# Mamba selective-scan block followed by a top-two mixture of experts

A Trainium2 kernel in raw Bass, and a series of changes to it. Each change is traced through the code, then its result is given.

Each of the five engines runs its own instruction stream over `over_batches`. Iteration `it` prepares batch `it + 1` (`ahead`), scans batch `it` (`scan`), routes and starts the experts of batch `it - 1` (`post`), and finishes batch `it - 2` (`late`). The sync queue loads inputs, spreads `delta` and `du` into eight-slot rings and makes copies such as `x1e`. TensorE fills PSUM tiles, ScalarE evaluates the activations, VectorE runs the scans, norms and routing, and Pool does a few multiplies. Buffers such as `sp1`, `delta`, `x1e` and `xo` exist once and are reused for every batch. Only semaphores order the engines, and each wait count that belongs to a batch is a fixed number of increments per batch times the batch index plus an offset.

## The inputs

The reference program's inputs, by name, type and shape:

~~~text
L0_attn_x: float32 [8, 512, 128]
L0_attn_ln_g: float32 [128]
L0_attn_ln_b: float32 [128]
L0_attn_W_in: float32 [128, 512]
L0_attn_conv_w: float32 [256, 1, 4]
L0_attn_conv_b: float32 [256]
L0_attn_W_xp: float32 [256, 40]
L0_attn_W_dt: float32 [8, 256]
L0_attn_dt_bias: float32 [256]
L0_attn_A_log: float32 [256, 16]
L0_attn_D_skip: float32 [256]
L0_attn_W_out: float32 [256, 128]
L0_ffn_W_router: float32 [128, 8]
L0_ffn_b_router: float32 [8]
L0_ffn_W1: float32 [8, 128, 512]
L0_ffn_b1: float32 [8, 512]
L0_ffn_W2: float32 [8, 512, 128]
L0_ffn_b2: float32 [8, 128]
~~~

## The kernel

This version passes the check below.

~~~python
from contextlib import ExitStack
import concourse.bass as bass
from concourse import mybir
F32 = mybir.dt.float32
U32 = mybir.dt.uint32
I32 = mybir.dt.int32
ALU = mybir.AluOpType
ACT = mybir.ActivationFunctionType
AX = mybir.AxisListType
P = 128
EPS = 1e-5
L1P_A, L1P_K, L1P_KB = 0.24810788804420705, 0.3753309023989405, 0.19728378793895784
L1P_D, L1P_E = 0.25123911755073414, 0.9514290285127261
EXP_LN_TABLES = "natural_log_exp_and_others"
def reach(eng, *waits):
    for sem, count in waits:
        if not (isinstance(count, int) and count <= 0):
            eng.wait_ge(sem, count)
def mamba_moe_kernel(nc, x, ln_g, ln_b, W_in, conv_w, conv_b, W_xp, W_dt, dt_bias, A_log, D_skip,
                     W_out, W_router, b_router, W1, b1, W2, b2, out):
    NBATCH, T, D = x.shape
    DI = D_skip.shape[0]
    NST = A_log.shape[1]
    TAPS = conv_w.shape[2]
    RANK = W_dt.shape[0]
    E, _, DF = W1.shape
    assert D == P and T == 512 and DI == 2 * P and E == 8 and P % NST == 0
    NT = T // P
    NH = DI // P
    CG = P // NST
    NG = DI // CG
    NP = NG // 2
    GQ = 32 // CG
    FC = DF // P
    UN = E * FC
    LAG = 5
    RING, PRE = 8, 4
    SS = NG
    NEW0 = 10
    SPLIT = 24
    RT = 10
    NPA, NPC = 10, 5
    ctx = ExitStack()
    with ctx:
        def sb(name, shape, dt=F32):
            return ctx.enter_context(nc.sbuf_tensor(name, shape, dt))
        def ps(name, shape):
            return ctx.enter_context(nc.psum_tensor(name, shape, F32))
        def sem(name):
            return ctx.enter_context(nc.semaphore(name))
        NROW = NG + UN + 3 * NH + 2
        rows = sb("rows", [P, P])
        cols = sb("cols", [P, NROW])
        Amat = sb("Amat", [P, NG])
        win = sb("win", [P, 2 * DI])
        cwb = sb("cwb", [P, DI * TAPS])
        wconv = sb("wconv", [P, TAPS, DI])
        wxp = sb("wxp", [P, NH, RANK + 2 * NST])
        wbc = sb("wbc", [P, NH, 2, P])
        wdt = sb("wdt", [RANK, DI])
        wout = sb("wout", [P, NH, D])
        wrt = sb("wrt", [P, E])
        brb = sb("brb", [P, E])
        w1 = sb("w1", [P, E, DF])
        w2 = sb("w2", [P, E, FC, D])
        b2s = sb("b2s", [E, D])
        ident = sb("ident", [P, P])
        sel = sb("sel", [P, GQ, 32])
        iota_i = sb("iota_i", [P, E], I32)
        iota_f = sb("iota_f", [P, E])
        B1C = NG
        CBC, DTC, DSC, GC, BC = (B1C + UN + k for k in (0, NH, 2 * NH, 3 * NH, 3 * NH + 1))
        xa = sb("xa", [P, NT, D])
        xha = sb("xha", [P, NT, D])
        xn = sb("xn", [P, NT, D])
        xnT = sb("xnT", [P, TAPS - 1 + T])
        uza = sb("uza", [P, 2 * NH, T])
        bca = sb("bca", [P, 2, T])
        dtlo = sb("dtlo", [RANK, T])
        delta = sb("delta", [P, NH, T])
        du = sb("du", [P, NH, T])
        st = sb("st", [P, NT, 6])
        mv = sb("mv", [P, NT, 2])
        rs = sb("rs", [P, NT])
        rq = sb("rq", [P, 2, NT])
        rs2 = sb("rs2", [P, NT])
        bcc = sb("bcc", [P, 2, T])
        dring = sb("dring", [P, RING, 2, T])
        uring = sb("uring", [P, RING, 2, T])
        uzc = sb("uzc", [P, 2 * NH, T])
        xc = sb("xc", [P, NT, D])
        xhc = sb("xhc", [P, NT, D])
        yg = sb("yg", [P, NH, T])
        r1 = sb("r1", [P, NT, D])
        x1 = sb("x1", [P, NT, D])
        xfT = sb("xfT", [P, T])
        stc = sb("stc", [P, NT, 6])
        mvc = sb("mvc", [P, NT, 2])
        rsc = sb("rsc", [P, NT])
        sto = sb("sto", [P, NT, 6])
        mvo = sb("mvo", [P, NT, 2])
        rso = sb("rso", [P, NT])
        fence = sb("fence", [P, 1])
        csts = sb("csts", [P, 4])
        sp1 = sb("sp1", [P, NH, T])
        sp2 = sb("sp2", [P, NH, T])
        lg = sb("lg", [P, NT, E])
        mx = sb("mx", [P, NT, E])
        ix = sb("ix", [P, NT, E], U32)
        ixf = sb("ixf", [P, NT, 2])
        m1 = sb("m1", [P, NT, E])
        m2 = sb("m2", [P, NT, E])
        ex = sb("ex", [P, NT, E])
        sm = sb("sm", [P, NT])
        wr = sb("wr", [P, NT, E])
        wrT = sb("wrT", [E, T])
        hb = sb("hb", [P, 2, FC, T])
        acc = sb("acc", [P, NT, D])
        x1e = sb("x1e", [P, NT, D])
        xo = sb("xo", [P, NT, D])
        ypsum = ps("ypsum", [P, NH, T])
        hpsum = ps("hpsum", [P, 2, T])
        opsum = ps("opsum", [P, 2, T])
        work = ps("work", [P, 2, T])
        rows_loaded, proj_loaded, ffn_loaded = sem("rows_loaded"), sem("proj_loaded"), sem("ffn_loaded")
        const_made, cols_turned, cols_copied, a_exp = (sem("const_made"), sem("cols_turned"),
                                                       sem("cols_copied"), sem("a_exp"))
        a_made, w_folded, pads_made = sem("a_made"), sem("w_folded"), sem("pads_made")
        x_loaded, x_copied, uz_copied = sem("x_loaded"), sem("x_copied"), sem("uz_copied")
        b_copied, c_copied, x1_copied = sem("b_copied"), sem("c_copied"), sem("x1_copied")
        out_stored = sem("out_stored")
        delta_spread = [sem(f"delta_spread{r}") for r in range(RING)]
        du_spread = [sem(f"du_spread{r}") for r in range(RING)]
        norm_a, xh_ready = sem("norm_a"), sem("xh_ready")
        db_done, scan_done, y_skip = sem("db_done"), sem("scan_done"), sem("y_skip")
        norm_c, r1_ready, x1_ready, xf_ready = (sem("norm_c"), sem("r1_ready"), sem("x1_ready"),
                                                sem("xf_ready"))
        route, w_ready, b2_added = sem("route"), sem("w_ready"), sem("b2_added")
        acc_done, norm_o, out_ready = sem("acc_done"), sem("norm_o"), sem("out_ready")
        rs_ready, rsc_ready, rso_ready = sem("rs_ready"), sem("rsc_ready"), sem("rso_ready")
        xn_ready, pa_read, silu_done = sem("xn_ready"), sem("pa_read"), sem("silu_done")
        lp_ready = sem("lp_ready")
        soft, exp_done = sem("soft"), sem("exp_done")
        xfT_ready, route_exp, wrT_ready = sem("xfT_ready"), sem("route_exp"), sem("wrT_ready")
        relu_done = sem("relu_done")
        hc_done, delta_ready, du_ready, gated = (sem("hc_done"), sem("delta_ready"), sem("du_ready"),
                                                 sem("gated"))
        summed, pa_filled, pc_filled = sem("summed"), sem("pa_filled"), sem("pc_filled")
        h_filled, o_filled = sem("h_filled"), sem("o_filled")
        def over_batches(eng, iteration):
            def flags(it):
                return dict(ahead=it + 1 < NBATCH, scan=0 <= it < NBATCH, post=0 <= it - 1 < NBATCH,
                            late=0 <= it - 2 < NBATCH)
            for it in (-1, 0, 1):
                iteration(it, **flags(it))
            with eng.Fori(2, NBATCH - 1) as it:
                iteration(it, ahead=True, scan=True, post=True, late=True)
            for it in (NBATCH - 1, NBATCH, NBATCH + 1):
                iteration(it, **flags(it))
        def new_units(s):
            n = s - NEW0
            return [2 * n, 2 * n + 1] if 0 <= n < 2 else [n + 2] if n >= 2 else []
        def old_units(s):
            cut = [24, 26, 28, 29, 31, 33, 35, 37]
            return list(range(cut[s], cut[s + 1])) if s + 1 < len(cut) else []
        assert SS - NEW0 + 2 == SPLIT and UN + LAG == 37
        block = ctx.enter_context(nc.Block())
        @block.sync
        def _(sp):
            sp.dma_start(rows[0:NG, :], A_log.rearrange("(g c) n -> g (c n)", c=CG)).then_inc(rows_loaded, 16)
            sp.dma_start(rows[B1C:B1C + UN, :], b1.rearrange("e (f p) -> (e f) p", p=P)).then_inc(rows_loaded, 16)
            for at, v in ((CBC, conv_b), (DTC, dt_bias), (DSC, D_skip), (GC, ln_g), (BC, ln_b)):
                k = v.shape[0] // P
                sp.dma_start(rows[at:at + k, :], v.rearrange("(h p) -> h p", p=P)).then_inc(rows_loaded, 16)
            sp.dma_start(xa[:, :, :], x[0].rearrange("(i p) d -> p i d", p=P)).then_inc(x_loaded, 16)
            sp.dma_start(win[:, :], W_in).then_inc(proj_loaded, 16)
            sp.dma_start(cwb[:, :], conv_w.rearrange("c a k -> (c a k)").partition_broadcast(P)).then_inc(proj_loaded, 16)
            sp.dma_start(wxp[:, :, :], W_xp.rearrange("(h p) n -> p h n", p=P)).then_inc(proj_loaded, 16)
            sp.dma_start(wdt[:, :], W_dt).then_inc(proj_loaded, 16)
            sp.dma_start(wout[:, :, :], W_out.rearrange("(h p) n -> p h n", p=P)).then_inc(ffn_loaded, 16)
            sp.dma_start(wrt[:, :], W_router).then_inc(ffn_loaded, 16)
            sp.dma_start(brb[:, :], b_router.partition_broadcast(P)).then_inc(ffn_loaded, 16)
            sp.dma_start(b2s[:, :], b2).then_inc(ffn_loaded, 16)
            for e in range(E):
                sp.dma_start(w1[:, e, :], W1[e]).then_inc(ffn_loaded, 16)
                sp.dma_start(w2[:, e, :, :], W2[e].rearrange("(f p) n -> p f n", p=P)).then_inc(ffn_loaded, 16)
            def spread(it, j):
                pair = NP * it + j
                if j == 0:
                    sp.wait_ge(du_ready, it + 1)
                reach(sp, (summed, pair - RING + 1))
                for i in range(2):
                    g = 2 * j + i
                    c0 = (g * CG) % P
                    for src, ring, n, loaded in ((delta, dring, RING, delta_spread), (du, uring, RING, du_spread)):
                        rowsrc = src[c0:c0 + CG, g * CG // P, :].unsqueeze(1).broadcast_to([CG, NST, T])
                        sp.dma_start(ring[:, j % n, i, :], rowsrc).then_inc(loaded[j % n], 16)
            def iteration(it, ahead, scan, post, late):
                if scan:
                    reach(sp, (db_done, NP * it))
                    sp.dma_start(bcc[:, 0, :], bca[:, 0, :]).then_inc(b_copied, 16)
                    reach(sp, (hc_done, NP * it))
                    sp.dma_start(bcc[:, 1, :], bca[:, 1, :]).then_inc(c_copied, 16)
                    spread(it, 4)
                    spread(it, 5)
                    reach(sp, (gated, NH * it))
                    sp.dma_start(uzc[:, :, :], uza[:, :, :]).then_inc(uz_copied, 16)
                    reach(sp, (x1_ready, it))
                    sp.dma_start(xc[:, :, :], xa[:, :, :]).then_inc(x_copied, 16)
                    sp.dma_start(xhc[:, :, :], xha[:, :, :]).then_inc(x_copied, 16)
                if ahead and not (isinstance(it, int) and it < 0):
                    sp.wait_ge(x_copied, 32 * (it + 1))
                    sp.dma_start(xa[:, :, :], x[bass.ds(it + 1, 1)].rearrange("a (i p) d -> p (a i) d", p=P)
                                 ).then_inc(x_loaded, 16)
                if scan:
                    for j in range(6, 11):
                        spread(it, j)
                if post:
                    reach(sp, (out_ready, it - 1), (x1_ready, it))
                    sp.dma_start(x1e[:, :, :], x1[:, :, :]).then_inc(x1_copied, 16)
                if late:
                    sp.wait_ge(out_ready, it - 1)
                    sp.dma_start(out[bass.ds(it - 2, 1)].rearrange("a (i p) d -> p (a i) d", p=P), xo[:, :, :]
                                 ).then_inc(out_stored, 16)
                if scan:
                    for j in range(11, NP):
                        spread(it, j)
                if ahead:
                    for j in range(PRE):
                        spread(it + 1, j)
            over_batches(sp, iteration)
            sp.wait_ge(out_stored, 16 * NBATCH)
        @block.gpsimd
        def _(pool):
            pool.memset(ident[:, :], 0.0).then_inc(const_made, 1)
            pool.memset(sel[:, :, :], 1.0).then_inc(const_made, 1)
            pool.iota(iota_i[:, :], [[1, E]], base=0, channel_multiplier=0).then_inc(const_made, 1)
            pool.wait_ge(const_made, 3)
            pool.affine_select(out=ident[:, :], in_=ident[:, :], compare_op=ALU.not_equal, fill=1.0, base=0,
                               pattern=[[-1, P]], channel_multiplier=1).then_inc(const_made, 1)
            pool.affine_select(out=sel[:, :, :], in_=sel[:, :, :], compare_op=ALU.is_ge, fill=0.0, base=0,
                               pattern=[[P, GQ], [-NST, 32]], channel_multiplier=1).then_inc(const_made, 1)
            pool.wait_ge(const_made, 5)
            pool.affine_select(out=sel[:, :, :], in_=sel[:, :, :], compare_op=ALU.is_ge, fill=0.0, base=NST - 1,
                               pattern=[[-P, GQ], [NST, 32]], channel_multiplier=-1).then_inc(const_made, 1)
            def states_to_output(it, j):
                if j == 0:
                    pool.wait_ge(c_copied, 16 * (it + 1))
                pool.wait_ge(scan_done, NP * it + j + 1)
                h = uring[:, j % RING, :, :]
                c = bcc[:, 1, :].unsqueeze(1).broadcast_to([P, 2, T])
                pool.tensor_tensor(h, h, c, ALU.mult).then_inc(hc_done, 1)
            def gate(b, h):
                pool.wait_ge(y_skip, NH * b + h + 1)
                pool.tensor_tensor(yg[:, h, :], yg[:, h, :], uzc[:, NH + h, :], ALU.mult).then_inc(gated, 1)
            def steps_of_time(b):
                pool.wait_ge(delta_ready, b + 1)
                pool.wait_ge(silu_done, b + 1)
                pool.tensor_tensor(du[:, :, :], delta[:, :, :], uza[:, 0:NH, :], ALU.mult).then_inc(du_ready, 1)
            def iteration(it, ahead, scan, post, late):
                for s in range(SS):
                    if s == 0 and post:
                        states_to_output(it - 1, NP - 1)
                    if s == 3 and post:
                        gate(it - 1, 1)
                    if s >= 2 and s % 2 == 0 and scan:
                        states_to_output(it, s // 2 - 1)
                    if s == 20 and scan:
                        gate(it, 0)
                    if s == 27 and ahead:
                        steps_of_time(it + 1)
            over_batches(pool, iteration)
        @block.scalar
        def _(act):
            act.preload_act_table_set(EXP_LN_TABLES)
            act.wait_ge(cols_turned, 1)
            act.activation(cols[:, :], work[:, 0, 0:NROW], ACT.Copy).then_inc(cols_copied, 1)
            act.wait_ge(cols_copied, 1)
            act.activation(Amat[:, :], cols[:, 0:NG], ACT.Exp).then_inc(a_exp, 1)
            def decay(it, g):
                j, i = g // 2, g % 2
                if isinstance(it, int) and it == 0 and g == 0:
                    act.wait_ge(a_made, 1)
                if i == 0:
                    act.wait_ge(delta_spread[j % RING], 32 * ((NP // RING) * it + j // RING + 1))
                act.activation(dring[:, j % RING, i, :], dring[:, j % RING, i, :], ACT.Exp,
                               scale=Amat[:, g:g + 1]).then_inc(exp_done, 1)
            def read_proj(b, k, outs):
                act.wait_ge(pa_filled, NPA * b + k + 1)
                for n, (o, i, f, kw) in enumerate(outs):
                    last = act.activation(o, i, f, **kw)
                last.then_inc(pa_read, 1)
                return last
            def relu(b, u):
                e, f = u // FC, u % FC
                act.wait_ge(h_filled, UN * b + u + 1)
                if f == 0:
                    reach(act, (o_filled, UN * b + FC * (e - 1)))
                act.activation(hb[:, e % 2, f, :], hpsum[:, u % 2, :], ACT.Relu,
                               bias=cols[:, B1C + u:B1C + u + 1]).then_inc(relu_done, 1)
            def inverse_deviation(dst, var, ready, count):
                act.activation(dst[:, :], var, ACT.Ln, bias=csts[:, 0:1]).then_inc(ready, 1)
                act.wait_ge(ready, count - 1)
                act.activation(dst[:, :], dst[:, :], ACT.Exp, scale=-0.5).then_inc(ready, 1)
            def iteration(it, ahead, scan, post, late):
                for s in range(SS):
                    if scan and s + 2 < NG:
                        decay(it, s + 2)
                    if ahead and s + 2 >= NG:
                        decay(it + 1, s + 2 - NG)
                    if late:
                        for k in old_units(s):
                            if k < UN:
                                relu(it - 2, k)
                        if s == 8:
                            act.wait_ge(norm_o, 3 * (it - 2) + 2)
                            inverse_deviation(rso, mvo[:, :, 1], rso_ready, 2 * (it - 2) + 2)
                    if post:
                        b = it - 1
                        if s in (6, 7):
                            act.wait_ge(norm_c, 5 * b + (2, 5)[s - 6])
                            inverse_deviation(rsc, mvc[:, :, 1], rsc_ready, 4 * b + (2, 4)[s - 6])
                        if s == 9:
                            act.wait_ge(pc_filled, NPC * b + 2)
                            act.activation(xfT[:, :], work[:, 1, :], ACT.Copy).then_inc(xfT_ready, 1)
                        for k in new_units(s):
                            relu(b, k)
                        if s == 11:
                            act.wait_ge(route, RT * b + 3)
                            act.activation(ex[:, :, :], ex[:, :, :], ACT.Exp).then_inc(route_exp, 1)
                        if s == 12:
                            act.wait_ge(pc_filled, NPC * b + 4)
                            act.activation(wrT[:, :], work[0:E, 1, :], ACT.Copy).then_inc(wrT_ready, 1)
                    if ahead:
                        b = it + 1
                        if s == 10:
                            if isinstance(it, int) and it < 0:
                                act.wait_ge(pads_made, 1)
                            act.wait_ge(norm_a, 4 * b + 2)
                            inverse_deviation(rs, mv[:, :, 1], rs_ready, 4 * b + 2)
                        if s == 11:
                            act.wait_ge(norm_a, 4 * b + 4)
                            inverse_deviation(rs2, rq[:, 1, :], rs_ready, 4 * b + 4)
                        if s == 12:
                            act.wait_ge(rs_ready, 4 * b + 4)
                            act.wait_ge(xh_ready, b + 1)
                            for i in range(NT):
                                last = act.activation(xn[:, i, :], xha[:, i, :], ACT.Copy, scale=rs2[:, i:i + 1])
                            last.then_inc(xn_ready, 1)
                        if s == 13:
                            read_proj(b, 0, [(xnT[:, TAPS - 1:], work[:, 1, :], ACT.Identity,
                                              dict(scale=cols[:, GC:GC + 1], bias=cols[:, BC:BC + 1]))])
                        if s in (15, 16, 17, 18):
                            k = s - 15
                            if k == 0:
                                reach(act, (uz_copied, 16 * (it + 1)))
                            kw = dict(bias=cols[:, CBC + k:CBC + k + 1]) if k < NH else {}
                            read_proj(b, 1 + k, [(uza[:, k, :], work[:, k % 2, :], ACT.Identity, kw)])
                        if s == 19:
                            act.wait_ge(pa_read, NPA * b + 5)
                            act.activation(uza[:, :, :], uza[:, :, :], ACT.Silu).then_inc(silu_done, 1)
                            act.preload_act_table_set(EXP_LN_TABLES)
                        if s == 21:
                            reach(act, (b_copied, 16 * (it + 1)))
                            read_proj(b, 5, [(bca[:, 0, :], work[:, 0, :], ACT.Copy, {})])
                            reach(act, (c_copied, 16 * (it + 1)))
                            read_proj(b, 6, [(bca[:, 1, :], work[:, 1, :], ACT.Copy, {})])
                            read_proj(b, 7, [(dtlo[:, :], work[0:RANK, 0, :], ACT.Copy, {})])
                        if s == 23:
                            for r in range(RING // 2, RING):
                                reach(act, (du_spread[r], 32 * (NP // RING) * (it + 1)),
                                      (delta_spread[r], 32 * (NP // RING) * (it + 1)))
                            for h in range(NH):
                                bias = dict(bias=cols[:, DTC + h:DTC + h + 1])
                                v = work[:, 1 - h, :]
                                read_proj(b, 8 + h, [(delta[:, h, :], v, ACT.Abs, bias),
                                                     (du[:, h, :], v, ACT.Relu, bias)])
                            act.wait_ge(pa_read, NPA * b + 10)
                            act.activation(delta[:, :, :], delta[:, :, :], ACT.Exp, scale=-1.0).then_inc(soft, 1)
                            act.wait_ge(soft, 5 * b + 1)
                            act.activation(sp1[:, :, :], delta[:, :, :], ACT.Identity, bias=csts[:, 1:2]).then_inc(soft, 1)
                        if s == 25:
                            act.wait_ge(lp_ready, 4 * b + 2)
                            act.activation(delta[:, :, :], sp1[:, :, :], ACT.Square).then_inc(soft, 1)
                            act.wait_ge(soft, 5 * b + 3)
                            act.activation(sp2[:, :, :], delta[:, :, :], ACT.Square, bias=csts[:, 2:3]).then_inc(soft, 1)
                            act.wait_ge(soft, 5 * b + 4)
                            act.activation(sp2[:, :, :], sp2[:, :, :], ACT.Square, bias=csts[:, 3:4],
                                           scale=L1P_K).then_inc(soft, 1)
            over_batches(act, iteration)
        @block.tensor
        def _(pe):
            pe.wait_ge(rows_loaded, 7 * 16)
            pe.wait_ge(const_made, 6)
            pe.transpose(work[:, 0, 0:NROW], rows[0:NROW, :], ident[0:NROW, 0:NROW]).then_inc(cols_turned, 1)
            def sum_states(it, j):
                pe.wait_ge(hc_done, NP * it + j + 1)
                if 2 * j % (NG // NH) == 0:
                    h = 2 * j // (NG // NH)
                    reach(pe, (y_skip, NH * (it - 1) + h + 1))
                for i in range(2):
                    g = 2 * j + i
                    strip = 32 * ((g // GQ) % (P // 32))
                    last = pe.matmul(ypsum[strip:strip + 32, g * CG // P, :], sel[:, g % GQ, :],
                                     uring[:, j % RING, i, :], start=(g % GQ == 0), stop=(g % GQ == GQ - 1),
                                     tile_position=(0, strip))
                last.then_inc(summed, 1)
            def proj(b, k, products, prior=None):
                if prior is not None:
                    reach(pe, prior)
                pe.wait_ge(pa_read, NPA * b + max(k - 1, 1))
                for n, (o, w, r) in enumerate(products):
                    last = pe.matmul(o, w, r, start=(n == 0), stop=(n == len(products) - 1))
                last.then_inc(pa_filled, 1)
            def ffn(b, k):
                if k < UN:
                    e, f = k // FC, k % FC
                    if k == 0:
                        pe.wait_ge(xfT_ready, b + 1)
                    reach(pe, (relu_done, UN * b + k - 1))
                    pe.matmul(hpsum[:, k % 2, :], w1[:, e, f * P:(f + 1) * P], xfT[:, :],
                              start=True, stop=True).then_inc(h_filled, 1)
                if k >= LAG:
                    e, i = (k - LAG) // FC, (k - LAG) % FC
                    pe.wait_ge(relu_done, UN * b + FC * (e + 1))
                    if i == 0:
                        reach(pe, (acc_done, E * b + e - 1))
                    for f in range(FC):
                        last = pe.matmul(opsum[:, e % 2, i * P:(i + 1) * P], hb[:, e % 2, f, i * P:(i + 1) * P],
                                         w2[:, e, f, :], start=(f == 0), stop=(f == FC - 1))
                    last.then_inc(o_filled, 1)
            def iteration(it, ahead, scan, post, late):
                for s in range(SS):
                    if post and s in (0, 2):
                        sum_states(it - 1, NP - 2 + s // 2)
                    if scan and s >= 4 and s % 2 == 0:
                        sum_states(it, s // 2 - 2)
                    if late:
                        for k in old_units(s):
                            ffn(it - 2, k)
                    if post:
                        b = it - 1
                        if s == 5:
                            if isinstance(it, int) and it == 1:
                                pe.wait_ge(ffn_loaded, 16 * (4 + 2 * E))
                            pe.wait_ge(gated, NH * (b + 1))
                            pe.wait_ge(pa_read, NPA * (it + 1) if scan else NPA * NBATCH)
                            for i in range(NT):
                                for h in range(NH):
                                    last = pe.matmul(work[:, 0, i * P:(i + 1) * P], yg[:, h, i * P:(i + 1) * P],
                                                     wout[:, h, :], start=(h == 0), stop=(h == NH - 1))
                            last.then_inc(pc_filled, 1)
                        if s == 9:
                            pe.wait_ge(xf_ready, b + 1)
                            for i in range(NT):
                                last = pe.transpose(work[:, 1, i * P:(i + 1) * P], r1[:, i, :], ident[:, :])
                            last.then_inc(pc_filled, 1)
                        if s == 10:
                            pe.wait_ge(xfT_ready, b + 1)
                            pe.wait_ge(r1_ready, b + 1)
                            for i in range(NT):
                                last = pe.matmul(work[:, 0, i * E:(i + 1) * E], xfT[:, i * P:(i + 1) * P],
                                                 wrt[:, :], start=True, stop=True)
                            last.then_inc(pc_filled, 1)
                        for k in new_units(s):
                            ffn(b, k)
                        if s == 12:
                            pe.wait_ge(w_ready, b + 1)
                            for i in range(NT):
                                last = pe.transpose(work[0:E, 1, i * P:(i + 1) * P], wr[:, i, :], ident[:, :])
                            last.then_inc(pc_filled, 1)
                        if s == 13:
                            pe.wait_ge(wrT_ready, b + 1)
                            for i in range(NT):
                                last = pe.matmul(work[:, 0, i * P:(i + 1) * P], wrT[:, i * P:(i + 1) * P],
                                                 b2s[:, :], start=True, stop=True)
                            last.then_inc(pc_filled, 1)
                    if ahead:
                        b = it + 1
                        if s == 13:
                            pe.wait_ge(xn_ready, b + 1)
                            reach(pe, (wrT_ready, it))
                            for i in range(NT):
                                last = pe.transpose(work[:, 1, i * P:(i + 1) * P], xn[:, i, :], ident[:, :])
                            last.then_inc(pa_filled, 1)
                        if s in (14, 15):
                            h = s - 14
                            if isinstance(it, int) and it < 0:
                                pe.wait_ge(w_folded, 1)
                                pe.wait_ge(cols_copied, 1)
                            proj(b, 1 + h, [(work[:, h, :], wconv[:, k, h * P:(h + 1) * P], xnT[:, k:k + T])
                                            for k in range(TAPS)], prior=(b2_added, it))
                        if s in (16, 17):
                            h = s - 16
                            proj(b, 3 + h, [(work[:, h, :], win[:, DI + h * P:DI + (h + 1) * P], xnT[:, TAPS - 1:])])
                        if s == 20:
                            pe.wait_ge(silu_done, b + 1)
                            for k in range(2):
                                proj(b, 5 + k, [(work[:, k, :], wbc[:, h, k, :], uza[:, h, :]) for h in range(NH)])
                        if s == 21:
                            proj(b, 7, [(work[0:RANK, 0, :], wxp[:, h, 0:RANK], uza[:, h, :]) for h in range(NH)])
                        if s == 22:
                            pe.wait_ge(pa_read, NPA * b + 8)
                            for h in range(NH):
                                proj(b, 8 + h, [(work[:, 1 - h, :], wdt[:, h * P:(h + 1) * P], dtlo[:, :])])
            over_batches(pe, iteration)
        @block.vector
        def _(dve):
            for k, c in enumerate((EPS, 2.0, L1P_A, L1P_KB)):
                dve.memset(csts[:, k:k + 1], c)
            dve.memset(xnT[:, 0:TAPS - 1], 0.0).then_inc(pads_made, 1)
            dve.wait_ge(const_made, 3)
            dve.tensor_copy(iota_f[:, :], iota_i[:, :]).then_inc(pads_made, 1)
            dve.wait_ge(proj_loaded, 4 * 16)
            for k in range(TAPS):
                dve.tensor_tensor(wconv[:, k, :], win[:, 0:DI], cwb[:, :].rearrange("p (c k) -> p k c", k=TAPS)[:, k, :],
                                  ALU.mult)
            for h in range(NH):
                for k in range(2):
                    n0 = RANK + k * NST
                    last = dve.tensor_copy(wbc[:, h, k, :].rearrange("p (c n) -> p c n", n=NST),
                                           wxp[:, h, n0:n0 + NST].unsqueeze(1).broadcast_to([P, CG, NST]))
            last.then_inc(w_folded, 1)
            dve.wait_ge(a_exp, 1)
            dve.tensor_scalar(Amat[:, :], Amat[:, :], -1.0, None, ALU.mult).then_inc(a_made, 1)
            def token_stats(src, st_, mv_, steps, base):
                for i in range(NT):
                    last = dve.bn_stats(st_[:, i, :], src[:, i, :])
                last.then_inc(steps, 1)
                dve.wait_ge(steps, base + 1)
                dve.memset(fence[:, :], 0.0)
                for i in range(NT):
                    last = dve.bn_aggr(mv_[:, i, :], st_[:, i, :])
                last.then_inc(steps, 1)
            def normalize(dst, src, mv_, rs_):
                for i in range(NT):
                    last = dve.tensor_scalar(dst[:, i, :], src[:, i, :], mv_[:, i, 0:1], rs_[:, i:i + 1],
                                             ALU.subtract, ALU.mult)
                return last
            def stats_ahead(b):
                dve.wait_ge(x_loaded, 16 * (b + 1))
                token_stats(xa, st, mv, norm_a, 4 * b)
            def layernorms_ahead(b):
                dve.wait_ge(rs_ready, 4 * b + 2)
                reach(dve, (x_copied, 32 * b))
                reach(dve, (xn_ready, b))
                normalize(xha, xa, mv, rs).then_inc(xh_ready, 1)
                dve.tensor_tensor(rq[:, 0, :], mv[:, :, 1], rs[:, :], ALU.mult).then_inc(norm_a, 1)
                dve.wait_ge(norm_a, 4 * b + 3)
                dve.tensor_tensor(rq[:, 1, :], rq[:, 0, :], rs[:, :], ALU.mult).then_inc(norm_a, 1)
            def log1p_argument(b):
                dve.wait_ge(soft, 5 * b + 2)
                dve.reciprocal(sp1[:, :, :], sp1[:, :, :]).then_inc(lp_ready, 1)
                dve.wait_ge(lp_ready, 4 * b + 1)
                dve.tensor_tensor(sp1[:, :, :], sp1[:, :, :], delta[:, :, :], ALU.mult).then_inc(lp_ready, 1)
            def step_size(b):
                dve.wait_ge(soft, 5 * b + 5)
                dve.scalar_tensor_tensor(out=sp2[:, :, :], in0=delta[:, :, :], scalar=L1P_D, in1=sp2[:, :, :],
                                         op0=ALU.mult, op1=ALU.add).then_inc(lp_ready, 1)
                dve.wait_ge(lp_ready, 4 * b + 3)
                dve.scalar_tensor_tensor(out=sp2[:, :, :], in0=sp2[:, :, :], scalar=L1P_E, in1=sp1[:, :, :],
                                         op0=ALU.add, op1=ALU.mult).then_inc(lp_ready, 1)
                dve.wait_ge(lp_ready, 4 * b + 4)
                dve.scalar_tensor_tensor(out=delta[:, :, :], in0=sp2[:, :, :], scalar=2.0, in1=du[:, :, :],
                                         op0=ALU.mult, op1=ALU.add).then_inc(delta_ready, 1)
            def drive(it, j):
                if j == 0:
                    dve.wait_ge(b_copied, 16 * (it + 1))
                dve.wait_ge(du_spread[j % RING], 32 * ((NP // RING) * it + j // RING + 1))
                v = uring[:, j % RING, :, :]
                bb = bcc[:, 0, :].unsqueeze(1).broadcast_to([P, 2, T])
                dve.tensor_tensor(v, v, bb, ALU.mult).then_inc(db_done, 1)
            def scan_group(it, g):
                j, i = g // 2, g % 2
                if i == 0:
                    dve.wait_ge(db_done, NP * it + j + 1)
                dve.wait_ge(exp_done, NG * it + g + 1)
                v = uring[:, j % RING, i, :]
                ins = dve.tensor_tensor_scan(v, dring[:, j % RING, i, :], v, 0.0, ALU.mult, ALU.add)
                if i == 1:
                    ins.then_inc(scan_done, 1)
            def skip(b, h):
                if h == 0:
                    dve.wait_ge(uz_copied, 16 * (b + 1))
                    reach(dve, (pc_filled, NPC * (b - 1) + 1))
                dve.wait_ge(summed, NP * b + NP // NH * (h + 1))
                dve.scalar_tensor_tensor(out=yg[:, h, :], in0=uzc[:, h, :], scalar=cols[:, DSC + h:DSC + h + 1],
                                         in1=ypsum[:, h, :], op0=ALU.mult, op1=ALU.add).then_inc(y_skip, 1)
            def residual(b):
                dve.wait_ge(pc_filled, NPC * b + 1)
                dve.wait_ge(x_copied, 32 * (b + 1))
                dve.tensor_tensor(r1[:, :, :], work[:, 0, :].rearrange("p (i d) -> p i d", d=D), xhc[:, :, :],
                                  ALU.add).then_inc(r1_ready, 1)
                dve.wait_ge(r1_ready, b + 1)
                token_stats(r1, stc, mvc, norm_c, 5 * b)
            def residual_normed(b):
                dve.wait_ge(rsc_ready, 4 * b + 2)
                normalize(r1, r1, mvc, rsc).then_inc(norm_c, 1)
                dve.wait_ge(norm_c, 5 * b + 3)
                reach(dve, (x1_copied, 16 * b))
                dve.tensor_tensor(x1[:, :, :], r1[:, :, :], xc[:, :, :], ALU.add).then_inc(x1_ready, 1)
                dve.wait_ge(x1_ready, b + 1)
                token_stats(x1, stc, mvc, norm_c, 5 * b + 3)
            def experts_input(b):
                dve.wait_ge(rsc_ready, 4 * b + 4)
                normalize(r1, x1, mvc, rsc).then_inc(xf_ready, 1)
            def top_two(b):
                dve.wait_ge(pc_filled, NPC * b + 3)
                dve.tensor_tensor(lg[:, :, :], work[:, 0, 0:NT * E].rearrange("p (i e) -> p i e", e=E),
                                  brb[:, :].unsqueeze(1).broadcast_to([P, NT, E]), ALU.add).then_inc(route, 1)
                dve.wait_ge(route, RT * b + 1)
                dve.memset(fence[:, :], 0.0)
                for i in range(NT):
                    last = dve.max(mx[:, i, :], lg[:, i, :])
                last.then_inc(route, 1)
                dve.wait_ge(route, RT * b + 2)
                dve.tensor_tensor(ex[:, :, :], lg[:, :, :], mx[:, :, 0:1].broadcast_to([P, NT, E]),
                                  ALU.subtract).then_inc(route, 1)
                for i in range(NT):
                    last = dve.max_index(ix[:, i, :], mx[:, i, :], lg[:, i, :])
                last.then_inc(route, 1)
                dve.wait_ge(route, RT * b + 4)
                dve.tensor_copy(ixf[:, :, :], ix[:, :, 0:2]).then_inc(route, 1)
                dve.wait_ge(route, RT * b + 5)
                numbers = iota_f[:, :].unsqueeze(1).broadcast_to([P, NT, E])
                dve.tensor_tensor(m1[:, :, :], numbers, ixf[:, :, 0:1].broadcast_to([P, NT, E]), ALU.is_equal)
                dve.tensor_tensor(m2[:, :, :], numbers, ixf[:, :, 1:2].broadcast_to([P, NT, E]), ALU.is_equal
                                  ).then_inc(route, 1)
                dve.wait_ge(route, RT * b + 6)
                dve.tensor_tensor(m1[:, :, :], m1[:, :, :], m2[:, :, :], ALU.add).then_inc(route, 1)
            def softmax(b):
                dve.wait_ge(route_exp, b + 1)
                dve.wait_ge(route, RT * b + 7)
                dve.tensor_tensor(ex[:, :, :], ex[:, :, :], m1[:, :, :], ALU.mult).then_inc(route, 1)
                dve.wait_ge(route, RT * b + 8)
                dve.tensor_reduce(sm[:, :], ex[:, :, :], AX.X, ALU.add).then_inc(route, 1)
                dve.wait_ge(route, RT * b + 9)
                dve.reciprocal(sm[:, :], sm[:, :]).then_inc(route, 1)
                dve.wait_ge(route, RT * b + 10)
                dve.tensor_tensor(wr[:, :, :], ex[:, :, :], sm[:, :].unsqueeze(2).broadcast_to([P, NT, E]),
                                  ALU.mult).then_inc(w_ready, 1)
            def start_sum(b):
                dve.wait_ge(pc_filled, NPC * b + 5)
                dve.tensor_copy(acc[:, :, :], work[:, 0, :].rearrange("p (i d) -> p i d", d=D)).then_inc(b2_added, 1)
            def add_expert(b, e):
                dve.wait_ge(o_filled, UN * b + FC * (e + 1))
                if e == 0:
                    dve.wait_ge(b2_added, b + 1)
                else:
                    dve.wait_ge(acc_done, E * b + e)
                for i in range(NT):
                    last = dve.scalar_tensor_tensor(out=acc[:, i, :], in0=opsum[:, e % 2, i * P:(i + 1) * P],
                                                    scalar=wr[:, i, e:e + 1], in1=acc[:, i, :],
                                                    op0=ALU.mult, op1=ALU.add)
                last.then_inc(acc_done, 1)
            def output(b):
                dve.wait_ge(acc_done, E * (b + 1))
                token_stats(acc, sto, mvo, norm_o, 3 * b)
            def output_normed(b):
                dve.wait_ge(rso_ready, 2 * b + 2)
                reach(dve, (out_stored, 16 * b))
                normalize(xo, acc, mvo, rso).then_inc(norm_o, 1)
                dve.wait_ge(norm_o, 3 * b + 3)
                dve.wait_ge(x1_copied, 16 * (b + 1))
                dve.tensor_tensor(xo[:, :, :], xo[:, :, :], x1e[:, :, :], ALU.add).then_inc(out_ready, 1)
            def iteration(it, ahead, scan, post, late):
                for s in range(SS):
                    if scan and s % 2 == 0:
                        drive(it, s // 2)
                    if scan:
                        scan_group(it, s)
                    if late:
                        if s in (1, 3, 5, 7):
                            add_expert(it - 2, E - FC + s // 2)
                        if s == 8:
                            output(it - 2)
                        if s == 9:
                            output_normed(it - 2)
                    if post:
                        if s == 3:
                            skip(it - 1, 1)
                        if s == 6:
                            residual(it - 1)
                        if s == 7:
                            residual_normed(it - 1)
                        if s == 8:
                            experts_input(it - 1)
                        if s == 10:
                            if isinstance(it, int) and it == 1:
                                dve.wait_ge(pads_made, 2)
                                dve.wait_ge(ffn_loaded, 16 * (4 + 2 * E))
                            top_two(it - 1)
                        if s == 11:
                            softmax(it - 1)
                        if s == 13:
                            start_sum(it - 1)
                        if s in (17, 21, 25, 29):
                            add_expert(it - 1, (s - 17) // 4)
                    if ahead and s == 24:
                        log1p_argument(it + 1)
                    if ahead and s == 26:
                        step_size(it + 1)
                    if ahead and s == 10:
                        stats_ahead(it + 1)
                    if ahead and s == 11:
                        layernorms_ahead(it + 1)
                    if scan and s == 19:
                        skip(it, 0)
            over_batches(dve, iteration)
_INS = ['x', 'ln_g', 'ln_b', 'W_in', 'conv_w', 'conv_b', 'W_xp', 'W_dt', 'dt_bias', 'A_log', 'D_skip', 'W_out']
_FFN = ['W_router', 'b_router', 'W1', 'b1', 'W2', 'b2']
def kernel(**inputs):
    import numpy as _np
    import concourse.bacc as _bacc
    from concourse import mybir as _mybir
    from concourse.bass_utils import run_bass_kernel_spmd as _run
    nc = _bacc.Bacc("TRN2", target_bir_lowering=False, num_devices=1)
    arrays, args = {}, []
    for name in [f"L0_attn_{n}" for n in _INS] + [f"L0_ffn_{n}" for n in _FFN]:
        a = _np.ascontiguousarray(inputs[name])
        arrays[f"in_{name}"] = a
        args.append(nc.dram_tensor(f"in_{name}", a.shape, _mybir.dt.from_np(a.dtype), kind="ExternalInput").ap())
    shape = inputs["L0_attn_x"].shape
    args.append(nc.dram_tensor("out_x", shape, _mybir.dt.float32, kind="ExternalOutput").ap())
    mamba_moe_kernel(nc, *args)
    r = _run(nc, [arrays], core_ids=[0])
    return r.results[0]["out_x"]
~~~

## The check

Each version is built for the chip and then run in the instruction-level simulator with its race detector on. The run must end, and the outputs must be finite and agree with the reference within bounds. A version can fail by a data race (a PSUM bank conflict among them), a semaphore race, a deadlock, NaN or inf, wrong values, a read of memory that it has not written, or a refusal by the build. The simulator fills memory that was never written with NaN and refuses most reads of bytes that still belong to an earlier tile.

## Change 1, to the kernel above

~~~diff
--- before.py
+++ after.py
@@ -222,6 +222,10 @@
                     sp.wait_ge(out_ready, it - 1)
                     sp.dma_start(out[bass.ds(it - 2, 1)].rearrange("a (i p) d -> p (a i) d", p=P), xo[:, :, :]
                                  ).then_inc(out_stored, 16)
+                    sp.wait_ge(out_stored, 16 * (it - 1))
+                if post:
+                    sp.wait_ge(x1_ready, it)
+                    sp.dma_start(x1e[:, :, :], x1[:, :, :]).then_inc(x1_copied, 16)
                 if scan:
                     for j in range(11, NP):
                         spread(it, j)
@@ -377,14 +381,16 @@
                                                      (du[:, h, :], v, ACT.Relu, bias)])
                             act.wait_ge(pa_read, NPA * b + 10)
                             act.activation(delta[:, :, :], delta[:, :, :], ACT.Exp, scale=-1.0).then_inc(soft, 1)
-                            act.wait_ge(soft, 5 * b + 1)
-                            act.activation(sp1[:, :, :], delta[:, :, :], ACT.Identity, bias=csts[:, 1:2]).then_inc(soft, 1)
+                            act.wait_ge(soft, 6 * b + 1)
+                            act.activation(sp1[:, :, :], delta[:, :, :], ACT.Ln, bias=csts[:, 1:2]).then_inc(soft, 1)
+                            act.wait_ge(soft, 6 * b + 2)
+                            act.activation(sp1[:, :, :], sp1[:, :, :], ACT.Exp, scale=-1.0).then_inc(soft, 1)
                         if s == 25:
-                            act.wait_ge(lp_ready, 4 * b + 2)
+                            act.wait_ge(lp_ready, 3 * b + 1)
                             act.activation(delta[:, :, :], sp1[:, :, :], ACT.Square).then_inc(soft, 1)
-                            act.wait_ge(soft, 5 * b + 3)
+                            act.wait_ge(soft, 6 * b + 4)
                             act.activation(sp2[:, :, :], delta[:, :, :], ACT.Square, bias=csts[:, 2:3]).then_inc(soft, 1)
-                            act.wait_ge(soft, 5 * b + 4)
+                            act.wait_ge(soft, 6 * b + 5)
                             act.activation(sp2[:, :, :], sp2[:, :, :], ACT.Square, bias=csts[:, 3:4],
                                            scale=L1P_K).then_inc(soft, 1)
             over_batches(act, iteration)
@@ -549,18 +555,16 @@
                 dve.wait_ge(norm_a, 4 * b + 3)
                 dve.tensor_tensor(rq[:, 1, :], rq[:, 0, :], rs[:, :], ALU.mult).then_inc(norm_a, 1)
             def log1p_argument(b):
-                dve.wait_ge(soft, 5 * b + 2)
-                dve.reciprocal(sp1[:, :, :], sp1[:, :, :]).then_inc(lp_ready, 1)
-                dve.wait_ge(lp_ready, 4 * b + 1)
+                dve.wait_ge(soft, 6 * b + 3)
                 dve.tensor_tensor(sp1[:, :, :], sp1[:, :, :], delta[:, :, :], ALU.mult).then_inc(lp_ready, 1)
             def step_size(b):
-                dve.wait_ge(soft, 5 * b + 5)
+                dve.wait_ge(soft, 6 * b + 6)
                 dve.scalar_tensor_tensor(out=sp2[:, :, :], in0=delta[:, :, :], scalar=L1P_D, in1=sp2[:, :, :],
                                          op0=ALU.mult, op1=ALU.add).then_inc(lp_ready, 1)
-                dve.wait_ge(lp_ready, 4 * b + 3)
+                dve.wait_ge(lp_ready, 3 * b + 2)
                 dve.scalar_tensor_tensor(out=sp2[:, :, :], in0=sp2[:, :, :], scalar=L1P_E, in1=sp1[:, :, :],
                                          op0=ALU.add, op1=ALU.mult).then_inc(lp_ready, 1)
-                dve.wait_ge(lp_ready, 4 * b + 4)
+                dve.wait_ge(lp_ready, 3 * b + 3)
                 dve.scalar_tensor_tensor(out=delta[:, :, :], in0=sp2[:, :, :], scalar=2.0, in1=du[:, :, :],
                                          op0=ALU.mult, op1=ALU.add).then_inc(delta_ready, 1)
             def drive(it, j):
@@ -658,10 +662,9 @@
                 token_stats(acc, sto, mvo, norm_o, 3 * b)
             def output_normed(b):
                 dve.wait_ge(rso_ready, 2 * b + 2)
-                reach(dve, (out_stored, 16 * b))
+                dve.wait_ge(x1_copied, 16 * (b + 1))
                 normalize(xo, acc, mvo, rso).then_inc(norm_o, 1)
                 dve.wait_ge(norm_o, 3 * b + 3)
-                dve.wait_ge(x1_copied, 16 * (b + 1))
                 dve.tensor_tensor(xo[:, :, :], xo[:, :, :], x1e[:, :, :], ALU.add).then_inc(out_ready, 1)
             def iteration(it, ahead, scan, post, late):
                 for s in range(SS):
~~~

The change adds a second copy of `x1` into `x1e` after a wait on `out_stored`, forms the reciprocal by `Ln` and `Exp`, renumbers `soft` and `lp_ready`, and drops the `out_stored` wait in `output_normed`. Two things are to be checked: whether the new `soft` and `lp_ready` counts match the increments per batch, and whether `x1_copied` at `16 * (b + 1)` implies that the previous store has read `xo`.

ScalarE now adds six to `soft` per batch: `Exp` on `delta`, `Ln` and `Exp` on `sp1`, and three `Square`. `log1p_argument` at `6 * b + 3` names the reciprocal, and `step_size` at `6 * b + 6` names the last `Square`. VectorE adds three to `lp_ready`, and the waits `3 * b + 1` to `3 * b + 3` follow those three. The first place holds.

The earlier copy of `x1` into `x1e` stays in the code, so a batch is copied twice. In iteration 1 `post` is true and `late` is false, so no store and no `out_stored` wait stands between the two copies. The first waits for `x1_ready` at 1; the second waits for the same count and writes all of `x1e` again. Nothing waits for `x1_copied` in between, and the Trainium skill ("DMA: Bandwidth & Descriptors") states that two DMAs on one queue may finish their writes out of order. Two unordered writes meet on `x1e`.

`x1_copied` also grows by 32 per batch. After iteration 1 it holds 32, so `16 * (b + 1)` for batch 1 says nothing about the store of batch 0. That wait is first reached in iteration 3.

Verdict: it fails with a data race.

Result: the version failed with a data race.

~~~text
RaceCondition: Single-core race (core 0)
WRITE(x1e) without proper synchronization with prior op WRITE(x1e) that updates x1_copied to 16, but this WRITE only waited on x1_copied >= 0. Both are SDMA packets (numbered per (queue, engine) ring, over the whole run, in the order their producers registered them): prior is packets on HWDGE queue of SP (qSPDynamicHW) engines 0,1,2,3,4,5,6,7,8,9,10,11,12,13,14,15 (#152 on engine 0); current is packets on HWDGE queue of SP (qSPDynamicHW) engines 0,1,2,3,4,5,6,7,8,9,10,11,12,13,14,15 (#153 on engine 0): same ring (engine 0), but no packet from #152 up to (not including) #153 carries DMB or WB,  [cut]
[cut]
~~~

## Change 2, to the kernel above

~~~diff
--- before.py
+++ after.py
@@ -215,13 +215,14 @@
                 if scan:
                     for j in range(6, 11):
                         spread(it, j)
-                if post:
-                    reach(sp, (out_ready, it - 1), (x1_ready, it))
-                    sp.dma_start(x1e[:, :, :], x1[:, :, :]).then_inc(x1_copied, 16)
                 if late:
                     sp.wait_ge(out_ready, it - 1)
                     sp.dma_start(out[bass.ds(it - 2, 1)].rearrange("a (i p) d -> p (a i) d", p=P), xo[:, :, :]
                                  ).then_inc(out_stored, 16)
+                    sp.wait_ge(out_stored, 16 * (it - 1))
+                if post:
+                    sp.wait_ge(x1_ready, it)
+                    sp.dma_start(x1e[:, :, :], x1[:, :, :]).then_inc(x1_copied, 16)
                 if scan:
                     for j in range(11, NP):
                         spread(it, j)
@@ -377,14 +378,16 @@
                                                      (du[:, h, :], v, ACT.Relu, bias)])
                             act.wait_ge(pa_read, NPA * b + 10)
                             act.activation(delta[:, :, :], delta[:, :, :], ACT.Exp, scale=-1.0).then_inc(soft, 1)
-                            act.wait_ge(soft, 5 * b + 1)
-                            act.activation(sp1[:, :, :], delta[:, :, :], ACT.Identity, bias=csts[:, 1:2]).then_inc(soft, 1)
+                            act.wait_ge(soft, 6 * b + 1)
+                            act.activation(sp1[:, :, :], delta[:, :, :], ACT.Ln, bias=csts[:, 1:2]).then_inc(soft, 1)
+                            act.wait_ge(soft, 6 * b + 2)
+                            act.activation(sp1[:, :, :], sp1[:, :, :], ACT.Exp, scale=-1.0).then_inc(soft, 1)
                         if s == 25:
-                            act.wait_ge(lp_ready, 4 * b + 2)
+                            act.wait_ge(lp_ready, 3 * b + 1)
                             act.activation(delta[:, :, :], sp1[:, :, :], ACT.Square).then_inc(soft, 1)
-                            act.wait_ge(soft, 5 * b + 3)
+                            act.wait_ge(soft, 6 * b + 4)
                             act.activation(sp2[:, :, :], delta[:, :, :], ACT.Square, bias=csts[:, 2:3]).then_inc(soft, 1)
-                            act.wait_ge(soft, 5 * b + 4)
+                            act.wait_ge(soft, 6 * b + 5)
                             act.activation(sp2[:, :, :], sp2[:, :, :], ACT.Square, bias=csts[:, 3:4],
                                            scale=L1P_K).then_inc(soft, 1)
             over_batches(act, iteration)
@@ -658,10 +661,9 @@
                 token_stats(acc, sto, mvo, norm_o, 3 * b)
             def output_normed(b):
                 dve.wait_ge(rso_ready, 2 * b + 2)
-                reach(dve, (out_stored, 16 * b))
+                dve.wait_ge(x1_copied, 16 * (b + 1))
                 normalize(xo, acc, mvo, rso).then_inc(norm_o, 1)
                 dve.wait_ge(norm_o, 3 * b + 3)
-                dve.wait_ge(x1_copied, 16 * (b + 1))
                 dve.tensor_tensor(xo[:, :, :], xo[:, :, :], x1e[:, :, :], ALU.add).then_inc(out_ready, 1)
             def iteration(it, ahead, scan, post, late):
                 for s in range(SS):
~~~

The change moves the copy into `x1e` behind the output store and its completion, replaces the `out_stored` wait in `output_normed`, and has ScalarE form the reciprocal with new `soft` and `lp_ready` counts. Two things are to be checked: whether `x1_copied` at `16 * (b + 1)` implies that the earlier store has read `xo`, and whether ScalarE and VectorE agree on the `soft` and `lp_ready` counts per batch.

The copy of batch `b` is queued in iteration `b + 1`. Ahead of it the sync queue issues the store of batch `b - 1` and waits for `out_stored` at `16 * (it - 1)`, which is `16 * b`, the full count of the stores of batches 0 to `b - 1`. `output_normed(b)` waits for `x1_copied` at `16 * (b + 1)`, which includes copy `b`, before `normalize` writes `xo`. The previous store has then read `xo`, so the first place holds.

ScalarE's increments of `soft` in a batch are `Exp` on `delta`, `Ln` into `sp1`, `Exp` on `sp1` in place, and three `Square`. VectorE's `log1p_argument` is not in the diff. It waits for `5 * b + 2` and runs `dve.reciprocal` on `sp1` in place.

In batch 0 that count is 2, reached by the `Ln`. ScalarE's in-place `Exp` waits for `6 * b + 2`, also 2. Both engines may therefore read and write `sp1` from the same moment, and no line orders them: a data race on `sp1`. The wait for `lp_ready` at `3 * b + 1` is also met by that reciprocal, ahead of the multiply, but it stands later, at step 25.

Verdict: it fails with a data race.

Result: the version failed with a data race.

~~~text
RaceCondition: Single-core race (core 0)
READ(sp1) without proper synchronization with prior op WRITE(sp1) which is DVE instruction #31, but this READ is only synchronized with DVE instructions through #30.
Prior Instruction I-3337 : DVE Reciprocal wait:S[soft]>=2 out=[dt.float32@sp1_set:[[1024, 128], [1, 1024]]] in=[dt.float32@sp1_set:[[1024, 128], [1, 1024]]]  update:S[lp_ready]++1
Current Instruction I-805 : ACT Activation wait:S[soft]>=2 out=[dt.float32@sp1_set:[[1024, 128], [1, 1024]]] in=[dt.float32@sp1_set:[[1024, 128], [1, 1024]], 0, -1, 0] func=ActivationFunctionType.Exp  update:S[soft]++1
~~~

## Change 3, to the kernel above

~~~diff
--- before.py
+++ after.py
@@ -215,13 +215,14 @@
                 if scan:
                     for j in range(6, 11):
                         spread(it, j)
-                if post:
-                    reach(sp, (out_ready, it - 1), (x1_ready, it))
-                    sp.dma_start(x1e[:, :, :], x1[:, :, :]).then_inc(x1_copied, 16)
                 if late:
                     sp.wait_ge(out_ready, it - 1)
                     sp.dma_start(out[bass.ds(it - 2, 1)].rearrange("a (i p) d -> p (a i) d", p=P), xo[:, :, :]
                                  ).then_inc(out_stored, 16)
+                    sp.wait_ge(out_stored, 16 * (it - 1))
+                if post:
+                    sp.wait_ge(x1_ready, it)
+                    sp.dma_start(x1e[:, :, :], x1[:, :, :]).then_inc(x1_copied, 16)
                 if scan:
                     for j in range(11, NP):
                         spread(it, j)
@@ -377,14 +378,16 @@
                                                      (du[:, h, :], v, ACT.Relu, bias)])
                             act.wait_ge(pa_read, NPA * b + 10)
                             act.activation(delta[:, :, :], delta[:, :, :], ACT.Exp, scale=-1.0).then_inc(soft, 1)
-                            act.wait_ge(soft, 5 * b + 1)
-                            act.activation(sp1[:, :, :], delta[:, :, :], ACT.Identity, bias=csts[:, 1:2]).then_inc(soft, 1)
+                            act.wait_ge(soft, 6 * b + 1)
+                            act.activation(sp1[:, :, :], delta[:, :, :], ACT.Ln, bias=csts[:, 1:2]).then_inc(soft, 1)
+                            act.wait_ge(soft, 6 * b + 2)
+                            act.activation(sp1[:, :, :], sp1[:, :, :], ACT.Exp, scale=-1.0).then_inc(soft, 1)
                         if s == 25:
-                            act.wait_ge(lp_ready, 4 * b + 2)
+                            act.wait_ge(lp_ready, 3 * b + 1)
                             act.activation(delta[:, :, :], sp1[:, :, :], ACT.Square).then_inc(soft, 1)
-                            act.wait_ge(soft, 5 * b + 3)
+                            act.wait_ge(soft, 6 * b + 4)
                             act.activation(sp2[:, :, :], delta[:, :, :], ACT.Square, bias=csts[:, 2:3]).then_inc(soft, 1)
-                            act.wait_ge(soft, 5 * b + 4)
+                            act.wait_ge(soft, 6 * b + 5)
                             act.activation(sp2[:, :, :], sp2[:, :, :], ACT.Square, bias=csts[:, 3:4],
                                            scale=L1P_K).then_inc(soft, 1)
             over_batches(act, iteration)
@@ -549,18 +552,16 @@
                 dve.wait_ge(norm_a, 4 * b + 3)
                 dve.tensor_tensor(rq[:, 1, :], rq[:, 0, :], rs[:, :], ALU.mult).then_inc(norm_a, 1)
             def log1p_argument(b):
-                dve.wait_ge(soft, 5 * b + 2)
-                dve.reciprocal(sp1[:, :, :], sp1[:, :, :]).then_inc(lp_ready, 1)
-                dve.wait_ge(lp_ready, 4 * b + 1)
+                dve.wait_ge(soft, 6 * b + 3)
                 dve.tensor_tensor(sp1[:, :, :], sp1[:, :, :], delta[:, :, :], ALU.mult).then_inc(lp_ready, 1)
             def step_size(b):
-                dve.wait_ge(soft, 5 * b + 5)
+                dve.wait_ge(soft, 6 * b + 6)
                 dve.scalar_tensor_tensor(out=sp2[:, :, :], in0=delta[:, :, :], scalar=L1P_D, in1=sp2[:, :, :],
                                          op0=ALU.mult, op1=ALU.add).then_inc(lp_ready, 1)
-                dve.wait_ge(lp_ready, 4 * b + 3)
+                dve.wait_ge(lp_ready, 3 * b + 2)
                 dve.scalar_tensor_tensor(out=sp2[:, :, :], in0=sp2[:, :, :], scalar=L1P_E, in1=sp1[:, :, :],
                                          op0=ALU.add, op1=ALU.mult).then_inc(lp_ready, 1)
-                dve.wait_ge(lp_ready, 4 * b + 4)
+                dve.wait_ge(lp_ready, 3 * b + 3)
                 dve.scalar_tensor_tensor(out=delta[:, :, :], in0=sp2[:, :, :], scalar=2.0, in1=du[:, :, :],
                                          op0=ALU.mult, op1=ALU.add).then_inc(delta_ready, 1)
             def drive(it, j):
@@ -658,10 +659,9 @@
                 token_stats(acc, sto, mvo, norm_o, 3 * b)
             def output_normed(b):
                 dve.wait_ge(rso_ready, 2 * b + 2)
-                reach(dve, (out_stored, 16 * b))
+                dve.wait_ge(x1_copied, 16 * (b + 1))
                 normalize(xo, acc, mvo, rso).then_inc(norm_o, 1)
                 dve.wait_ge(norm_o, 3 * b + 3)
-                dve.wait_ge(x1_copied, 16 * (b + 1))
                 dve.tensor_tensor(xo[:, :, :], xo[:, :, :], x1e[:, :, :], ALU.add).then_inc(out_ready, 1)
             def iteration(it, ahead, scan, post, late):
                 for s in range(SS):
~~~

The change moves the copy into `x1e` behind the output store and its completion, replaces the `out_stored` wait in `output_normed`, and moves the reciprocal from VectorE to ScalarE with renumbered waits. Two things are to be checked: whether `x1_copied` at `16 * (b + 1)` implies that the previous store has read `xo`, and whether all `soft` and `lp_ready` counts match six and three increments per batch.

In iteration `b + 1` the sync queue issues the store of batch `b - 1`, waits for `out_stored` at `16 * (it - 1)`, which is `16 * b`, and only then issues the copy of batch `b`. The full count is `b` complete stores, so each has read `xo`. `output_normed(b)` waits for `x1_copied` at `16 * (b + 1)`, hence for copy `b`, before `normalize` writes `xo`. Copy `b + 1` cannot fill that count early, because the store in front of it waits for `out_ready` at `b + 1`, which `output_normed(b)` raises after reading `x1e`. Batch 0 has no earlier store. The copy's new place adds only the completion of that store in front of it. `out_ready` at `b` and `x1_ready` at `b + 1` were awaited there before, and `output_normed(b - 1)` and `residual_normed(b)` raise them in VectorE's iteration `b + 1`, so no circle forms.

ScalarE's six increments are `Exp` on `delta`, `Ln`, `Exp` on `sp1`, and three `Square`. VectorE multiplies after `6 * b + 3` and raises `lp_ready` to `3 * b + 1`, which ScalarE awaits before overwriting `delta`. The next two `Square` wait for `6 * b + 4` and `6 * b + 5`. `step_size` starts at `6 * b + 6`, and its own two increments serve `3 * b + 2` and `3 * b + 3`. Every count names its producer.

Verdict: it passes the check.

Result: the version passed the check.

## Change 4, to the kernel above

~~~diff
--- before.py
+++ after.py
@@ -658,10 +658,9 @@
                 token_stats(acc, sto, mvo, norm_o, 3 * b)
             def output_normed(b):
                 dve.wait_ge(rso_ready, 2 * b + 2)
-                reach(dve, (out_stored, 16 * b))
+                dve.wait_ge(x1_copied, 16 * (b + 1))
                 normalize(xo, acc, mvo, rso).then_inc(norm_o, 1)
                 dve.wait_ge(norm_o, 3 * b + 3)
-                dve.wait_ge(x1_copied, 16 * (b + 1))
                 dve.tensor_tensor(xo[:, :, :], xo[:, :, :], x1e[:, :, :], ALU.add).then_inc(out_ready, 1)
             def iteration(it, ahead, scan, post, late):
                 for s in range(SS):
~~~

The change removes the `out_stored` wait from `output_normed` and moves the `x1_copied` wait ahead of the `normalize` that writes `xo`. Two things are to be checked: whether the earlier `x1_copied` wait can always be met given what the sync queue waits for before that copy, and whether `x1_copied` at `16 * (b + 1)` implies that the store of the previous batch has finished reading `xo`.

`output_normed(b)` runs in iteration `b + 2`. The copy that brings `x1_copied` to `16 * (b + 1)` is queued in iteration `b + 1`, behind `out_ready` at `b` and `x1_ready` at `b + 1`. `output_normed(b - 1)` and `residual_normed(b)` raise those in VectorE's iteration `b + 1`, so the wait is always met.

On the sync queue the copy of batch `b` stands in front of the store of batch `b - 1` in that same iteration. `x1_copied` at `16 * (b + 1)` can therefore be reached before that store has been issued. While `scan` holds, `drive(it, 0)` waits for `b_copied`, a later 128-partition copy on the same queue; the Trainium skill ("DMA: Bandwidth & Descriptors") states that a later descriptor's completion on one engine means that an earlier one has finished reading.

At `it = NBATCH` `scan` is false and that wait is gone. The last spreads queued behind the store have a slowest dimension of `CG` = 8, so they use 8 of the 16 engines that read `xo`. `normalize` for batch `NBATCH - 2` then writes `xo` with nothing ordering it after the store's read, a data race.

Verdict: it fails with a data race.

Result: the version failed with a data race.

~~~text
RaceCondition: Single-core race (core 0)
WRITE(xo) without proper synchronization with prior op READ(xo) that updates out_stored to 96, but this WRITE only waited on out_stored >= 80. The prior op is SDMA packets on HWDGE queue of SP (qSPDynamicHW) engines 0,1,2,3,4,5,6,7,8,9,10,11,12,13,14,15 (#583 on engine 0).
Prior Instruction I-485 :  SP DMACopy wait:S[out_ready]>=6 out=[dt.float32@out_x_set+327680:[[128, 128], [16384, 4], [1, 128]]] in=[dt.float32@xo_set:[[512, 128], [128, 4], [1, 128]]] queue=qSPDynamicHW mode=Copy oob_is_err=True cce_op=AluOpType.bypass single_packet=False ant_dge_precooked=True  update:S[out_stored]+=16
[cut]
~~~
